# A change to a kernel

A Trainium2 kernel in raw Bass. Each change is traced through the code before it is run; then its result is given, and at the end why.

## The inputs

From the reference program:

~~~python
kernel_name = 'mk_dlrm_tower_d1_rec_r8_65f806'
~~~

The reference program's inputs, by name, type and shape:

~~~text
dense_ctx: float32 [512, 16]
ids: int32 [512, 8]
tbl_0: float32 [12500, 1024]
tbl_1: float32 [1250, 1024]
tbl_2: float32 [1000, 1024]
tbl_3: float32 [12500, 1024]
tbl_4: float32 [1000, 1024]
tbl_5: float32 [1250, 1024]
tbl_6: float32 [1250, 1024]
tbl_7: float32 [1250, 1024]
W_top1: float32 [1040, 512]
b_top1: float32 [512]
W_top2: float32 [512, 256]
b_top2: float32 [256]
W_top3: float32 [256, 1]
L0_rec_Wn1: float32 [1024, 1024]
L0_rec_bn1: float32 [1024]
L0_rec_Wn2: float32 [1024, 1024]
L0_rec_bn2: float32 [1024]
L0_rec_Wa1: float32 [2048, 1024]
L0_rec_ba1: float32 [1024]
L0_rec_Wa2: float32 [1024, 1024]
L0_rec_ba2: float32 [1024]
L0_rec_Wo1: float32 [2048, 1024]
L0_rec_bo1: float32 [1024]
L0_rec_Wo2: float32 [1024, 1024]
L0_rec_bo2: float32 [1024]
L0_rec_not_idx: int32 [2]
L0_rec_and_pairs: int32 [2, 2]
L0_rec_or_pairs: int32 [1, 2]
~~~

## The kernel

This version passes the check below. Parts that the changes do not touch are left out, as marked.

~~~python
from contextlib import ExitStack
import concourse.bass as bass
from concourse import mybir
P = 128
F32 = mybir.dt.float32
F32R = mybir.dt.float32r
I32 = mybir.dt.int32
ALU = mybir.AluOpType
ACT = mybir.ActivationFunctionType
AX = mybir.AxisListType
SCRATCH = 4096
N_NAT = 6
N_RAW = 4
N_SPLIT = 2
KG = 4
N_SLOTS = 8
def logic_tower(nc, dense, ids, fields, table, first_row, Wn1, Wn2, Wa1, Wa2, Wo1, Wo2, Wt1, Wt2, bias_rows, out):
    B, NF = ids.shape
    H = Wn1.shape[0]
    ND = dense.shape[1]
    T1, T2 = Wt1.shape[1], Wt2.shape[1]
    BT, KT = B // P, H // P
    M1, M2 = T1 // P, T2 // P
    N_BIAS = bias_rows.shape[0]
    assert B == 512 and KT == 2 * KG and M1 == KG and NF == 8 and ND <= P
    S_NOT1, S_NOT2, S_AND1, S_OR1, S_MIX, S_TOP1 = (n * KT for n in range(6))
    S_TOP2 = S_TOP1 + M1
    S_Y = S_TOP2 + M2
    G_NOT1, G_NOT2, G_AND1 = 0, 2 * KT, 4 * KT
    G_OR1, G_MIX, G_TOP1 = G_AND1 + 4 * KT, G_AND1 + 8 * KT, G_AND1 + 12 * KT
# ... lines 31 to 33 left out
    C_W3 = C_T2 + M2
    assert N_BIAS == C_W3 + M2
    U_REM = N_SLOTS * BT
    ring = [u % N_NAT for u in range(2 * BT)] + [u % BT for u in range(2 * BT)]
    ring += [(u + BT) % N_NAT for u in range(4 * BT)]
    nat_use = [ring[:u + 1].count(ring[u]) for u in range(U_REM)]
    nat_prior = [max((v for v in range(u) if ring[v] == ring[u]), default=None) for u in range(U_REM)]
    with ExitStack() as ctx:
        def sb(name, shape, dt):
            return ctx.enter_context(nc.sbuf_tensor(name, shape, dt))
        def sem(name):
            return ctx.enter_context(nc.semaphore(name))
# ... lines 46 to 49 left out
        nat = sb("nat", [P, N_NAT, H], F32)
        w_raw = sb("w_raw", [P, N_RAW, KG, P], F32)
        w_hi = sb("w_hi", [P, N_SPLIT, KG, P], F32R)
        w_lo = sb("w_lo", [P, N_SPLIT, KG, P], F32R)
        ident = sb("ident", [P, P], F32)
        bias = sb("bias", [P, N_BIAS], F32)
        mix_bias = sb("mix_bias", [P, KT], F32)
        rows_i = sb("rows_i", [P, BT, N_SLOTS], I32)
        field_rows_i = sb("field_rows_i", [P, BT, NF], I32)
        rem_e = sb("rem_e", [P, NF], F32)
        rem_t = sb("rem_t", [P, 2], F32)
        one_by_count = sb("one_by_count", [P, 1], F32)
        flags = sb("flags", [P, 2, N_SLOTS], I32)
        rem_rows = tanh_out[:, 0, :, :].rearrange("p k b -> p (k b)").rearrange("p (t h) -> p t h", t=BT)
        rem_sum = tanh_out[:, 1, :, :].rearrange("p k b -> p (k b)").rearrange("p (t h) -> p t h", t=BT)
        setup = and_hidden[:, :, :].rearrange("p k b -> p (k b)")
        used = [0]
        def scratch(n, dt=F32):
            at, used[0] = used[0], used[0] + n
            v = setup[:, at:at + n]
            return v if dt == F32 else v.bitcast(dt)
        ids_i = scratch(BT * NF, I32).rearrange("p (t f) -> p t f", t=BT)
        ids_f = scratch(BT * NF).rearrange("p (t f) -> p t f", t=BT)
# ... lines 73 to 75 left out
        first_f = scratch(NF)
        field_no_i = scratch(NF, I32)
        field_no = scratch(NF)
        is_field = scratch(N_SLOTS * NF).rearrange("p (s f) -> p s f", s=N_SLOTS)
        picked = scratch(BT * N_SLOTS * NF).rearrange("p (t s f) -> p t s f", t=BT, s=N_SLOTS)
        rows_f = scratch(BT * N_SLOTS).rearrange("p (t s) -> p t s", t=BT)
        is_not = scratch(3 * N_SLOTS).rearrange("p (a s) -> p a s", a=3)
        paired = scratch(NF)
        remains = scratch(NF)
# ... lines 85 to 91 left out
        TAIL_W, TAIL_X = KT - 2, KT - 1
        top_out = tanh_out[:, 1, 0:M2, :]
        y_row = tanh_out[0:1, 1, M2, :]
        mm = ctx.enter_context(nc.psum_tensor("mm", [P, 2, 2, B], F32))
        tp = ctx.enter_context(nc.psum_tensor("tp", [P, 2, KT, P], F32))
        rem_dram = nc.dram_tensor("rem_dram", [P, BT, H], F32, kind="Internal").ap()
        ids_in = sem("ids_in")
        fields_in = sem("fields_in")
        first_in = sem("first_in")
        bias_in = sem("bias_in")
        dense_in = sem("dense_in")
        dense_w_in = sem("dense_w_in")
        nat_in = [sem(f"nat_in{n}") for n in range(N_NAT)]
        rem_in = [sem(f"rem_in{n}") for n in range(BT)]
        raw_in = [sem(f"raw_in{n}") for n in range(N_RAW)]
        const_made = sem("const_made")
        setup_step = sem("setup_step")
        rows_ready = sem("rows_ready")
# ... lines 110 to 114 left out
        rem_back = sem("rem_back")
# ... lines 116 to 120 left out
        w_ready = sem("w_ready")
        w_used = sem("w_used")
        transposed = sem("transposed")
        fill_hi = sem("fill_hi")
        filled = sem("filled")
        pair_hi = sem("pair_hi")
        pair_lo = sem("pair_lo")
# ... lines 128 to 133 left out
        evacuated = sem("evacuated")
# ... lines 135 to 139 left out
        def _(sp):
            def granule(w, k_tile, m, g, q):
                if not (isinstance(g, int) and g < N_RAW):
                    sp.wait_ge(w_ready, g - N_RAW + 1)
                src = w[k_tile * P:(k_tile + KG) * P, bass.ds(m * P, P)].rearrange("(k p) n -> p k n", p=P)
                sp.dma_start(w_raw[:, q, :, :], src).then_inc(raw_in[q], 16)
            def two_steps(parts, g0, i):
                for n in range(2 * len(parts)):
                    half, part = divmod(n, len(parts))
                    w, k_tile = parts[part]
                    granule(w, k_tile, i * 2 + half, i * (2 * len(parts)) + (g0 + n), (g0 + n) % N_RAW)
            not1 = [(Wn1, 0), (Wn1, KG)]
            two_steps(not1, G_NOT1, 0)
            with sp.Fori(1, KT // 2) as i:
                two_steps(not1, G_NOT1, i)
            with sp.Fori(0, KT // 2) as i:
                two_steps([(Wn2, 0), (Wn2, KG)], G_NOT2, i)
            with sp.Fori(0, KT // 2) as i:
                two_steps([(Wa1, n * KG) for n in range(4)], G_AND1, i)
            with sp.Fori(0, KT // 2) as i:
                two_steps([(Wo1, n * KG) for n in range(4)], G_OR1, i)
            with sp.Fori(0, KT // 2) as i:
                two_steps([(Wa2, 0), (Wa2, KG), (Wo2, 0), (Wo2, KG)], G_MIX, i)
            with sp.Fori(0, M1 // 2) as i:
                two_steps([(Wt1, 0), (Wt1, KG)], G_TOP1, i)
            for m in range(M2):
                granule(Wt2, 0, m, G_TOP2 + m, (G_TOP2 + m) % N_RAW)
            sp.wait_ge(y_ready, 1)
            sp.dma_start(out.rearrange("b o -> o b"), y_row).then_inc(stored, 16)
            sp.wait_ge(stored, 16)
        @block.gpsimd
        def _(pool):
            pool.iota(field_no_i, pattern=[[1, NF]], base=0, channel_multiplier=0).then_inc(const_made, 1)
            pool.memset(ident[:, :], 0.0).then_inc(const_made, 1)
            pool.memset(rem_sum, 0.0).then_inc(const_made, 1)
            pool.wait_ge(const_made, 3)
            pool.affine_select(out=ident[:, :], in_=ident[:, :], compare_op=ALU.not_equal, fill=1.0, base=0,
                               pattern=[[-1, P]], channel_multiplier=1).then_inc(const_made, 1)
            def gather(u):
                slot, bt = divmod(u, BT)
                if nat_prior[u] is not None:
                    pool.wait_ge(transposed, nat_prior[u] + 1)
                pool.indirect_dma_start(
                    nat[:, ring[u], :], None, table,
                    bass.IndirectOffsetOnAxis(ap=rows_i[:, bt, slot:slot + 1], axis=0)
                ).then_inc(nat_in[ring[u]], 16)
            pool.wait_ge(rows_ready, 1)
            for u in range(2 * BT):
                gather(u)
            pool.wait_ge(rows_ready, 2)
            for f in range(NF):
                for bt in range(BT):
                    if f:
                        pool.wait_ge(rem_used, (f - 1) * BT + bt + 1)
                    pool.indirect_dma_start(
                        rem_rows[:, bt, :], None, table,
                        bass.IndirectOffsetOnAxis(ap=field_rows_i[:, bt, f:f + 1], axis=0)
                    ).then_inc(rem_in[bt], 16)
            pool.wait_ge(rem_used, NF * BT)
            pool.dma_start(rem_dram, rem_sum).then_inc(rem_stored, 16)
            for u in range(2 * BT, U_REM):
                gather(u)
            pool.wait_ge(transposed, U_REM)
            pool.wait_ge(rem_stored, 16)
            pool.dma_start(nat[:, 0:BT, :], rem_dram).then_inc(rem_back, 16)
            pool.memset(nat[:, BT:BT + 2, 0:B], 0.0).then_inc(tail_zeroed, 1)
            pool.wait_ge(tail_zeroed, 1)
            pool.dma_start(dense_nat[:, :, 0:ND], dense.rearrange("(t p) d -> p t d", p=P)).then_inc(dense_in, 16)
            pool.dma_start(dense_w[0:ND, :], Wt1[H:H + ND, :]).then_inc(dense_w_in, 16)
        @block.tensor
        def _(pe):
            def transpose_rows(u, i=0):
                if u < U_REM:
                    pe.wait_ge(nat_in[ring[u]], i * 16 + 16 * nat_use[u])
                    buf = ring[u]
                else:
                    pe.wait_ge(rem_back, 16)
                    buf = u - U_REM
                if u >= 2:
                    pe.wait_ge(filled, i * BT + (u - 1))
                for k in range(KT):
                    last = pe.transpose(tp[:, u % 2, k, :], nat[:, buf, k * P:(k + 1) * P], ident[:, :])
                last.then_inc(transposed, 1)
            def products(bank, wh, wl, x, k, first, last):
                for j, buf in enumerate(x):
                    pe.matmul(bank[:, j, :], wh, x_hi[:, buf, k, :], start=first, stop=False)
                    pe.matmul(bank[:, j, :], wh, x_lo[:, buf, k, :], start=False, stop=False)
                for j, buf in enumerate(x):
                    ins = pe.matmul(bank[:, j, :], wl, x_hi[:, buf, k, :], start=False, stop=last)
                return ins
            def step(t, g, parity, operands, before=None, after=None, q0=0, dense_m=None):
                bank = mm[:, parity, :, :]
                pe.wait_ge(evacuated, t - 1) if not (isinstance(t, int) and t < 2) else None
                if dense_m is not None:
                    pe.wait_ge(tail_ready, 2)
                    cols = slice(dense_m * P, (dense_m + 1) * P)
                    products(bank, x_hi[:, 1, TAIL_W, cols], x_lo[:, 1, TAIL_W, cols], (1,), TAIL_X, True, False)
                n = sum(size for _, size in operands)
                tiles = [(x, k) for x, size in operands for k in range(size)]
                for at, (x, k) in enumerate(tiles):
                    if at % KG == 0:
                        pe.wait_ge(w_ready, g + at // KG + 1)
                    if before and at in before:
                        pe.wait_ge(*before[at])
                    q = (q0 + at // KG) % N_SPLIT
                    ins = products(bank, w_hi[:, q, at % KG, :], w_lo[:, q, at % KG, :], x, k,
                                   at == 0 and dense_m is None, at == n - 1)
                    if at % KG == KG - 1:
                        ins.then_inc(w_used, 1)
                    if after and at in after:
                        transpose_rows(after[at])
            def stage(t0, g0, operands, first, last, before=None):
                granules = sum(size for _, size in operands) // KG
                with pe.Fori(first, last) as i:
                    for half in range(2):
                        step(i * 2 + (t0 + half), i * (2 * granules) + (g0 + half * granules), half, operands, before)
            pe.wait_ge(bias_in, 16)
            pe.wait_ge(const_made, 4)
            pe.transpose(mm[:, 0, 0, 0:N_BIAS], bias_raw[0:N_BIAS, :], ident[0:N_BIAS, 0:N_BIAS]).then_inc(bias_turned, 1)
            for u in range(BT):
                transpose_rows(u)
            pe.wait_ge(bias_ready, 1)
            for x in range(2):
                pe.wait_ge(filled, (x + 1) * BT)
                for k in range(KT):
                    q, kk = divmod(k, KG)
                    pe.wait_ge(w_ready, q + 1)
                    ins = products(mm[:, 0, x:x + 1, :], w_hi[:, q, kk, :], w_lo[:, q, kk, :], (x,), k,
                                   k == 0, k == KT - 1)
                    if x == 1 and kk == KG - 1:
                        ins.then_inc(w_used, 1)
                    if x == 0 and k % 2 == 0:
                        transpose_rows(BT + k // 2)
            nots = [((0, 1), KT)]
            step(1, G_NOT1 + 2, 1, nots)
            stage(S_NOT1, G_NOT1, nots, 1, KT // 2)
            with pe.Fori(0, 2) as i:
                for n in range(BT):
                    step(i * BT + (S_NOT2 + n), i * (2 * BT) + (G_NOT2 + 2 * n), n % 2, [((2, 3), KT)],
                         {KT - 1: (evacuated, S_NOT2)})
                    transpose_rows(2 * BT + n, i)
            pairs = [((0, 1), KT), ((2, 3), KT)]
            before = {k: (pair_lo, 2 * k + 2) for k in range(KT)} | {KT: (filled, 6 * BT)}
            step(S_AND1, G_AND1, 0, pairs, before, after={k: 4 * BT + k for k in range(KT)})
            step(S_AND1 + 1, G_AND1 + 4, 1, pairs)
            stage(S_AND1, G_AND1, pairs, 1, KT // 2 - 1)
            step(S_OR1 - 2, G_OR1 - 8, 0, pairs)
            step(S_OR1 - 1, G_OR1 - 4, 1, pairs, after={KT + k: 6 * BT + k for k in range(KT)})
            stage(S_OR1, G_OR1, [((0,), KT), ((1,), KT)], 0, KT // 2,
                  {0: (filled, 7 * BT), KT: (filled, 8 * BT)})
            mixed = [((2,), KT), ((3,), KT)]
            before = {KT - 1: (and_ready, KT), 2 * KT - 1: (evacuated, S_MIX)}
            step(S_MIX, G_MIX, 0, mixed, before, after={KT + 2 * n: U_REM + n for n in range(BT)})
            pe.wait_ge(dense_in, 16)
            pe.wait_ge(filled, U_REM + BT - 1)
            for bt in range(BT):
                last = pe.transpose(tp[:, 0, bt, :], dense_nat[:, bt, :], ident[:, :])
            last.then_inc(tail_turned, 1)
            step(S_MIX + 1, G_MIX + 4, 1, mixed, before)
            stage(S_MIX, G_MIX, mixed, 1, KT // 2, before)
# ... lines 300 to 308 left out
        def column(c, m):
            return bias[:, bass.ds(m + c, 1)]
        def tile(t, m):
            return t[:, bass.ds(m, 1), :].rearrange("p k b -> p (k b)")
        @block.scalar
        def _(act):
            act.dma_start(ids_i, ids.rearrange("(t p) f -> p t f", p=P)).then_inc(ids_in, 16)
            act.dma_start(fields_i, fields.partition_broadcast(P)).then_inc(fields_in, 16)
            act.dma_start(first_i, first_row.partition_broadcast(P)).then_inc(first_in, 16)
            act.dma_start(bias_raw[0:N_BIAS, :], bias_rows).then_inc(bias_in, 16)
            def split(c, i=0, per=0):
                g = i * per + c
                act.wait_ge(raw_in[c % N_RAW], i * (16 * (per // N_RAW)) + 16 * (c // N_RAW + 1))
                if c >= N_SPLIT:
                    act.wait_ge(w_used, g - N_SPLIT + 1)
                act.activation(w_hi[:, c % N_SPLIT, :, :], w_raw[:, c % N_RAW, :, :], ACT.Copy).then_inc(w_hi_ready, 1)
            def fill(u, buf):
                slot, bt = divmod(u, BT)
                to = x_hi[:, buf, :, bt * P:(bt + 1) * P]
                act.wait_ge(transposed, u + 1)
                if slot < 2:
                    act.activation(to, tp[:, u % 2, :, :], ACT.Copy).then_inc(fill_hi, 1)
                    return
                if slot < 4:
                    with act.If(is_not_field[slot] == 0):
                        act.activation(to, tp[:, u % 2, :, :], ACT.Copy).then_inc(fill_hi, 1)
                    with act.Else():
                        act.sem_inc(fill_hi, 1)
                    return
                with act.If(is_not_field[slot] == 0):
                    act.activation(to, tp[:, u % 2, :, :], ACT.Copy).then_inc(fill_hi, 1)
                with act.Else():
                    of = tanh_out[:, bass.ds(which_not[slot], 1), :, bt * P:(bt + 1) * P]
                    act.activation(to, of.rearrange("p a k b -> p (a k) b"), ACT.Copy).then_inc(fill_hi, 1)
            def to_hidden(bufs, c):
                def evac(m, t, parity):
                    n = len(bufs)
                    for j in range(n):
# ... lines 347 to 354 left out
            def not2_evac(m, t, parity):
                act.wait_ge(rem_stored, 16)
                for j in range(2):
                    last = act.activation(tile(tanh_out[:, j, :, :], m), mm[:, parity, j, :], ACT.Tanh,
                                          bias=column(C_N2, m))
                last.then_inc(evac_act, 1)
                act.wait_ge(evac_act, t + 1)
                for buf in range(2):
                    with act.If(is_not_field[2 + buf] == 1):
                        of = tanh_out[:, bass.ds(which_not[2 + buf], 1), m, :]
                        act.activation(x_hi[:, buf, m, :], of.rearrange("p a b -> p (a b)"), ACT.Copy).then_inc(pair_hi, 1)
                    with act.Else():
                        act.sem_inc(pair_hi, 1)
            def and_evac(m, t, parity):
                act.activation(tile(and_hidden, m), mm[:, parity, 0, :], ACT.Relu, bias=column(C_A1, m))
                act.activation(mm[:, parity, 1, :], mm[:, parity, 1, :], ACT.Relu,
                               bias=column(C_A1, m)).then_inc(evac_act, 1)
            def or_evac(m, t, parity):
                act.activation(tile(x_hi[:, 2, :, :], m), tile(and_hidden, m), ACT.Copy).then_inc(and_hi, 1)
                to_hidden((3,), C_O1)(m, t, parity)
# ... lines 375 to 378 left out
            def step(i, half, t0, g0, granules, evac):
                per = 2 * granules
                c = g0 + half * granules
                for n in range(2, granules + 2):
                    split(c + n, i, per)
                act.wait_ge(w_used, i * per + c + granules)
                evac(i * 2 + half, i * 2 + (t0 + half), half)
            def stage(t0, g0, granules, evac, first=0, last=KT // 2):
                with act.Fori(first, last) as i:
                    for half in range(2):
                        step(i, half, t0, g0, granules, evac)
# ... lines 390 to 398 left out
            for m in range(KT):
                c = G_NOT2 + 2 * m
                split(c + 2)
                split(c + 3)
                act.wait_ge(w_used, c + 2)
                not2_evac(m, S_NOT2 + m, m % 2)
                fill(2 * BT + m, m // BT)
            for u in range(4 * BT, 5 * BT):
                fill(u, 2)
            split(G_AND1 + 2)
            for u in range(5 * BT, 6 * BT):
                fill(u, 3)
            for n in range(3, 6):
                split(G_AND1 + n)
            act.wait_ge(w_used, G_AND1 + 4)
            and_evac(0, S_AND1, 0)
            step(0, 1, S_AND1, G_AND1, 4, and_evac)
            stage(S_AND1, G_AND1, 4, and_evac, 1, KT // 2 - 1)
            step(KT // 2 - 1, 0, S_AND1, G_AND1, 4, and_evac)
            split(G_OR1 - 2)
            split(G_OR1 - 1)
            act.wait_ge(w_used, G_OR1 - 2)
            for u in range(6 * BT, 7 * BT):
                fill(u, 0)
# ... lines 423 to 449 left out
        def _(dve):
            done = [0]
            def link(ins):
                done[0] += 1
                ins.then_inc(setup_step, 1)
                dve.wait_ge(setup_step, done[0])
            dve.wait_ge(fields_in, 16)
            dve.wait_ge(const_made, 3)
            dve.tensor_copy(fields_f, fields_i).then_inc(setup_step, 1)
            dve.tensor_copy(field_no, field_no_i).then_inc(setup_step, 1)
            dve.wait_ge(ids_in, 16)
            dve.wait_ge(first_in, 16)
            dve.tensor_copy(ids_f, ids_i).then_inc(setup_step, 1)
            done[0] = 3
            link(dve.tensor_copy(first_f, first_i))
            dve.tensor_tensor(ids_f, ids_f, first_f.unsqueeze(1).to_broadcast([P, BT, NF]), ALU.add).then_inc(setup_step, 1)
            done[0] = 5
            link(dve.tensor_tensor(is_field, fields_f.unsqueeze(2).to_broadcast([P, N_SLOTS, NF]),
                                   field_no.unsqueeze(1).to_broadcast([P, N_SLOTS, NF]), ALU.is_equal))
            for bt in range(BT):
                last = dve.tensor_tensor(picked[:, bt, :, :], is_field,
                                         ids_f[:, bt, :].unsqueeze(1).to_broadcast([P, N_SLOTS, NF]), ALU.mult)
            link(last)
            link(dve.tensor_reduce(rows_f, picked, AX.X, ALU.add))
            dve.tensor_copy(rows_i[:, :, :], rows_f).then_inc(rows_ready, 1)
            dve.tensor_copy(field_rows_i[:, :, :], ids_f).then_inc(rows_ready, 1)
            link(dve.tensor_reduce(paired, is_field[:, 2:N_SLOTS, :].rearrange("p s f -> p f s"), AX.X, ALU.max))
            link(dve.tensor_scalar(remains, paired, -1.0, 1.0, ALU.mult, ALU.add))
            link(dve.tensor_reduce(other[:, 0:1], remains, AX.X, ALU.add))
            link(dve.tensor_scalar(other[:, 0:1], other[:, 0:1], float((N_SLOTS - 2) // 2), None, ALU.add))
            dve.reciprocal(one_by_count[:, :], other[:, 0:1]).then_inc(setup_step, 1)
            done[0] += 1
            link(dve.tensor_tensor(no_not, is_field[:, 0, :], is_field[:, 1, :], ALU.max))
# ... lines 483 to 500 left out
            dve.scalar_tensor_tensor(mix_bias[:, :], bias[:, C_A2:C_A2 + KT], 2.0, bias[:, C_O2:C_O2 + KT],
                                     ALU.mult, ALU.add).then_inc(bias_ready, 1)
            def split(c, i=0, per=0):
                dve.wait_ge(w_hi_ready, i * per + c + 1)
                dve.tensor_tensor(w_lo[:, c % N_SPLIT, :, :], w_raw[:, c % N_RAW, :, :],
                                  w_hi[:, c % N_SPLIT, :, :].bitcast(F32), ALU.subtract).then_inc(w_ready, 1)
            def fill(u, buf):
                slot, bt = divmod(u, BT)
                cols = slice(bt * P, (bt + 1) * P)
                to, hi = x_lo[:, buf, :, cols], x_hi[:, buf, :, cols].bitcast(F32)
                dve.wait_ge(fill_hi, u + 1)
                if slot < 2:
                    dve.tensor_tensor(to, tp[:, u % 2, :, :], hi, ALU.subtract).then_inc(filled, 1)
                    return
                if slot < 4:
                    with dve.If(is_not_field[slot] == 0):
                        dve.tensor_tensor(to, tp[:, u % 2, :, :], hi, ALU.subtract).then_inc(filled, 1)
                    with dve.Else():
                        dve.sem_inc(filled, 1)
                    return
                with dve.If(is_not_field[slot] == 0):
                    dve.tensor_tensor(to, tp[:, u % 2, :, :], hi, ALU.subtract).then_inc(filled, 1)
                with dve.Else():
                    of = tanh_out[:, bass.ds(which_not[slot], 1), :, cols].rearrange("p a k b -> p (a k) b")
                    dve.tensor_tensor(to, of, hi, ALU.subtract).then_inc(filled, 1)
            def lo_part(buf, m, src):
                return dve.tensor_tensor(tile(x_lo[:, buf, :, :], m), src,
                                         tile(x_hi[:, buf, :, :], m).bitcast(F32), ALU.subtract)
            def to_hidden(bufs):
                def evac(m, t, parity):
                    dve.wait_ge(evac_act, t + 1)
                    for j, buf in enumerate(bufs):
                        last = lo_part(buf, m, mm[:, parity, j, :])
                    last.then_inc(evacuated, 1)
                return evac
            def not2_evac(m, t, parity):
                dve.wait_ge(evac_act, t + 1)
                dve.sem_inc(evacuated, 1)
                for buf in range(2):
                    dve.wait_ge(pair_hi, 2 * m + buf + 1)
                    with dve.If(is_not_field[2 + buf] == 1):
                        of = tanh_out[:, bass.ds(which_not[2 + buf], 1), m, :]
                        dve.tensor_tensor(x_lo[:, buf, m, :], of.rearrange("p a b -> p (a b)"),
                                          x_hi[:, buf, m, :].bitcast(F32), ALU.subtract).then_inc(pair_lo, 1)
                    with dve.Else():
                        dve.sem_inc(pair_lo, 1)
            def and_evac(m, t, parity):
                dve.wait_ge(evac_act, t + 1)
                dve.tensor_tensor(tile(and_hidden, m), tile(and_hidden, m), mm[:, parity, 1, :],
                                  ALU.add).then_inc(evacuated, 1)
# ... lines 551 to 567 left out
            def mix_used(m):
                return m * 4 + (G_MIX + 4)
            def step(i, half, t0, g0, granules, evac):
                per = 2 * granules
                c = g0 + half * granules
                for n in range(2, granules + 2):
                    split(c + n, i, per)
                evac(i * 2 + half, i * 2 + (t0 + half), half)
            def stage(t0, g0, granules, evac, first=0, last=KT // 2):
                with dve.Fori(first, last) as i:
                    for half in range(2):
                        step(i, half, t0, g0, granules, evac)
            def not1_evac(m, t, parity):
# ... lines 581 to 583 left out
                for bt in range(BT):
                    dve.wait_ge(rem_in[bt], m * 16 + 16)
                    dve.scalar_tensor_tensor(rem_sum[:, bt, :], rem_rows[:, bt, :], rem_e[:, bass.ds(m, 1)],
                                             rem_sum[:, bt, :], ALU.mult, ALU.add).then_inc(rem_used, 1)
            split(0)
            split(1)
# ... lines 590 to 593 left out
            stage(S_NOT1, G_NOT1, 2, not1_evac, 1)
            is_not_field = {s: dve.value_load(flags[0:1, 0, s:s + 1], min_val=0, max_val=1) for s in range(2, N_SLOTS)}
            which_not = {s: dve.value_load(flags[0:1, 1, s:s + 1], min_val=0, max_val=1) for s in range(2, N_SLOTS)}
            for m in range(KT):
                split(G_NOT2 + 2 * m + 2)
                split(G_NOT2 + 2 * m + 3)
                not2_evac(m, S_NOT2 + m, m % 2)
                fill(2 * BT + m, m // BT)
            for u in range(4 * BT, 5 * BT):
                fill(u, 2)
            split(G_AND1 + 2)
            for u in range(5 * BT, 6 * BT):
                fill(u, 3)
            for n in range(3, 6):
                split(G_AND1 + n)
            and_evac(0, S_AND1, 0)
            step(0, 1, S_AND1, G_AND1, 4, and_evac)
            stage(S_AND1, G_AND1, 4, and_evac, 1, KT // 2 - 1)
            step(KT // 2 - 1, 0, S_AND1, G_AND1, 4, and_evac)
            split(G_OR1 - 2)
            split(G_OR1 - 1)
            for u in range(6 * BT, 7 * BT):
                fill(u, 0)
            split(G_OR1)
            for u in range(7 * BT, 8 * BT):
                fill(u, 1)
            split(G_OR1 + 1)
            and_evac(KT - 1, S_OR1 - 1, 1)
            dve.wait_ge(evacuated, S_OR1)
            stage(S_OR1, G_OR1, 4, or_evac)
            split(G_MIX + 2)
            split(G_MIX + 3)
            dve.wait_ge(evacuated, S_MIX)
            for bt in range(BT):
                u = U_REM + bt
                part = tanh_out[:, 0, :, bt * P:(bt + 1) * P]
                dve.wait_ge(transposed, u + 1)
                dve.tensor_tensor(part, part, tp[:, u % 2, :, :], ALU.add).then_inc(filled, 1)
            split(G_MIX + 4)
            split(G_MIX + 5)
            dve.wait_ge(filled, U_REM + BT)
            mix_evac(0, S_MIX, 0)
            dve.wait_ge(tail_hi, 1)
            dve.tensor_tensor(x_lo[:, 1, TAIL_X, :], tp[:, 0, 0:BT, :].rearrange("p t b -> p (t b)"),
                              x_hi[:, 1, TAIL_X, :].bitcast(F32), ALU.subtract).then_inc(tail_ready, 1)
            dve.wait_ge(tail_hi, 2)
            dve.tensor_tensor(x_lo[:, 1, TAIL_W, :], dense_w, x_hi[:, 1, TAIL_W, :].bitcast(F32),
# ... lines 641 to 648 left out
def kernel(dense_ctx, ids, tbl_0, tbl_1, tbl_2, tbl_3, tbl_4, tbl_5, tbl_6, tbl_7, W_top1, b_top1, W_top2, b_top2,
# ... lines 650 to 653 left out
    from concourse.bass_utils import run_bass_kernel_spmd
    tables = [tbl_0, tbl_1, tbl_2, tbl_3, tbl_4, tbl_5, tbl_6, tbl_7]
    sizes = [t.shape[0] for t in tables]
    arrays = {
        "dense": dense_ctx,
        "ids": ids,
        "fields": np.concatenate([np.ravel(L0_rec_not_idx), np.ravel(np.transpose(L0_rec_and_pairs)),
                                  np.ravel(L0_rec_or_pairs)]),
        "table": np.concatenate(tables),
        "first_row": np.array([sum(sizes[:n]) for n in range(len(sizes))], np.int32),
        "Wn1": L0_rec_Wn1, "Wn2": L0_rec_Wn2, "Wa1": L0_rec_Wa1, "Wa2": L0_rec_Wa2,
        "Wo1": L0_rec_Wo1, "Wo2": L0_rec_Wo2, "Wt1": W_top1, "Wt2": W_top2,
# ... lines 666 to 670 left out
    aps = {k: nc.dram_tensor(k, v.shape, mybir.dt.from_np(v.dtype), kind="ExternalInput").ap()
           for k, v in arrays.items()}
    out = nc.dram_tensor("out", (ids.shape[0], 1), F32, kind="ExternalOutput").ap()
# ... lines 674 to 676 left out
~~~

## The check

Each version is built for the chip and then run in the instruction-level simulator with its race detector on. The run must end, and the outputs must be finite and agree with the reference within bounds. A version can fail by a data race, a semaphore race, a deadlock, NaN or inf, wrong values, a read of memory that it has not written, or a refusal by the build. The simulator fills memory that was never written with NaN and refuses most reads of bytes that still belong to an earlier tile.

## Change 1, to the kernel above

~~~diff
--- before.py
+++ after.py
@@ -14,6 +14,9 @@
 N_SPLIT = 2
 KG = 4
 N_SLOTS = 8
+N_TURNED = 6
+Q = 4
+R = P // Q
 def logic_tower(nc, dense, ids, fields, table, first_row, Wn1, Wn2, Wa1, Wa2, Wo1, Wo2, Wt1, Wt2, bias_rows, out):
     B, NF = ids.shape
     H = Wn1.shape[0]
@@ -34,10 +37,8 @@
     C_W3 = C_T2 + M2
     assert N_BIAS == C_W3 + M2
     U_REM = N_SLOTS * BT
-    ring = [u % N_NAT for u in range(2 * BT)] + [u % BT for u in range(2 * BT)]
-    ring += [(u + BT) % N_NAT for u in range(4 * BT)]
-    nat_use = [ring[:u + 1].count(ring[u]) for u in range(U_REM)]
-    nat_prior = [max((v for v in range(u) if ring[v] == ring[u]), default=None) for u in range(U_REM)]
+    U_PAIR = 2 * BT
+    X_USES = [sum(u % N_NAT == n for u in range(U_PAIR)) for n in range(N_NAT)]
     with ExitStack() as ctx:
         def sb(name, shape, dt):
             return ctx.enter_context(nc.sbuf_tensor(name, shape, dt))
@@ -54,7 +55,8 @@
         ident = sb("ident", [P, P], F32)
         bias = sb("bias", [P, N_BIAS], F32)
         mix_bias = sb("mix_bias", [P, KT], F32)
-        rows_i = sb("rows_i", [P, BT, N_SLOTS], I32)
+        rows_i = sb("rows_i", [P, BT, 2], I32)
+        quarter_rows = sb("quarter_rows", [P, BT * Q, N_SLOTS - 2], I32)
         field_rows_i = sb("field_rows_i", [P, BT, NF], I32)
         rem_e = sb("rem_e", [P, NF], F32)
         rem_t = sb("rem_t", [P, 2], F32)
@@ -77,8 +79,13 @@
         field_no_i = scratch(NF, I32)
         field_no = scratch(NF)
         is_field = scratch(N_SLOTS * NF).rearrange("p (s f) -> p s f", s=N_SLOTS)
-        picked = scratch(BT * N_SLOTS * NF).rearrange("p (t s f) -> p t s f", t=BT, s=N_SLOTS)
-        rows_f = scratch(BT * N_SLOTS).rearrange("p (t s) -> p t s", t=BT)
+        picked = scratch(BT * 2 * NF).rearrange("p (t s f) -> p t s f", t=BT, s=2)
+        rows_f = scratch(BT * 2).rearrange("p (t s) -> p t s", t=BT)
+        quadrant = scratch(1)
+        q_ids_i = scratch(BT * Q * NF, I32).rearrange("p (t f) -> p t f", f=NF)
+        q_ids_f = scratch(BT * Q * NF).rearrange("p (t f) -> p t f", f=NF)
+        q_picked = scratch(BT * Q * (N_SLOTS - 2) * NF).rearrange("p (t s f) -> p t s f", f=NF, s=N_SLOTS - 2)
+        q_rows_f = scratch(BT * Q * (N_SLOTS - 2)).rearrange("p (t s) -> p t s", s=N_SLOTS - 2)
         is_not = scratch(3 * N_SLOTS).rearrange("p (a s) -> p a s", a=3)
         paired = scratch(NF)
         remains = scratch(NF)
@@ -94,10 +101,21 @@
         y_row = tanh_out[0:1, 1, M2, :]
         mm = ctx.enter_context(nc.psum_tensor("mm", [P, 2, 2, B], F32))
         tp = ctx.enter_context(nc.psum_tensor("tp", [P, 2, KT, P], F32))
+        quarters = table.rearrange("r (i c) -> (r i) c", i=Q)
+        def raw_buf(u):
+            return u % 2
+        def turned_buf(u):
+            n = (u - U_PAIR) % N_TURNED
+            if n >= N_TURNED - 2:
+                return tp[:, n - (N_TURNED - 2), :, :]
+            return nat[:, 2 + n, :].rearrange("p (k b) -> p k b", k=KT)
+        def by_tile(rows):
+            return rows.rearrange("p (c k) -> p k c", k=KT)
         rem_dram = nc.dram_tensor("rem_dram", [P, BT, H], F32, kind="Internal").ap()
         ids_in = sem("ids_in")
         fields_in = sem("fields_in")
         first_in = sem("first_in")
+        q_ids_in = sem("q_ids_in")
         bias_in = sem("bias_in")
         dense_in = sem("dense_in")
         dense_w_in = sem("dense_w_in")
@@ -121,6 +139,7 @@
         w_ready = sem("w_ready")
         w_used = sem("w_used")
         transposed = sem("transposed")
+        turned = sem("turned")
         fill_hi = sem("fill_hi")
         filled = sem("filled")
         pair_hi = sem("pair_hi")
@@ -154,7 +173,9 @@
                 two_steps(not1, G_NOT1, i)
             with sp.Fori(0, KT // 2) as i:
                 two_steps([(Wn2, 0), (Wn2, KG)], G_NOT2, i)
-            with sp.Fori(0, KT // 2) as i:
+            for n in range(8):
+                granule(Wa1, (n // 4 * 2 + n % 2) * KG, n // 2 % 2, G_AND1 + n, (G_AND1 + n) % N_RAW)
+            with sp.Fori(1, KT // 2) as i:
                 two_steps([(Wa1, n * KG) for n in range(4)], G_AND1, i)
             with sp.Fori(0, KT // 2) as i:
                 two_steps([(Wo1, n * KG) for n in range(4)], G_OR1, i)
@@ -175,31 +196,39 @@
             pool.wait_ge(const_made, 3)
             pool.affine_select(out=ident[:, :], in_=ident[:, :], compare_op=ALU.not_equal, fill=1.0, base=0,
                                pattern=[[-1, P]], channel_multiplier=1).then_inc(const_made, 1)
-            def gather(u):
+            def gather(rows, tab, index, signal):
+                pool.indirect_dma_start(rows, None, tab,
+                                        bass.IndirectOffsetOnAxis(ap=index, axis=0)).then_inc(signal, 16)
+            def gather_quarters(u):
                 slot, bt = divmod(u, BT)
-                if nat_prior[u] is not None:
-                    pool.wait_ge(transposed, nat_prior[u] + 1)
-                pool.indirect_dma_start(
-                    nat[:, ring[u], :], None, table,
-                    bass.IndirectOffsetOnAxis(ap=rows_i[:, bt, slot:slot + 1], axis=0)
-                ).then_inc(nat_in[ring[u]], 16)
+                if u < U_PAIR + 2:
+                    pool.wait_ge(transposed, U_PAIR)
+                else:
+                    pool.wait_ge(turned, u - U_PAIR - 1)
+                for g in range(Q):
+                    n = bt * Q + g
+                    gather(nat[:, raw_buf(u), g * (H // Q):(g + 1) * (H // Q)], quarters,
+                           quarter_rows[:, n, slot - 2:slot - 1], nat_in[raw_buf(u)])
             pool.wait_ge(rows_ready, 1)
-            for u in range(2 * BT):
-                gather(u)
-            pool.wait_ge(rows_ready, 2)
+            for u in range(U_PAIR):
+                slot, bt = divmod(u, BT)
+                if u >= N_NAT:
+                    pool.wait_ge(transposed, u - N_NAT + 1)
+                gather(nat[:, u % N_NAT, :], table, rows_i[:, bt, slot:slot + 1], nat_in[u % N_NAT])
+            pool.wait_ge(rows_ready, 3)
             for f in range(NF):
                 for bt in range(BT):
                     if f:
                         pool.wait_ge(rem_used, (f - 1) * BT + bt + 1)
-                    pool.indirect_dma_start(
-                        rem_rows[:, bt, :], None, table,
-                        bass.IndirectOffsetOnAxis(ap=field_rows_i[:, bt, f:f + 1], axis=0)
-                    ).then_inc(rem_in[bt], 16)
+                    gather(rem_rows[:, bt, :], table, field_rows_i[:, bt, f:f + 1], rem_in[bt])
+                if f == 0:
+                    gather_quarters(U_PAIR)
+                    gather_quarters(U_PAIR + 1)
             pool.wait_ge(rem_used, NF * BT)
             pool.dma_start(rem_dram, rem_sum).then_inc(rem_stored, 16)
-            for u in range(2 * BT, U_REM):
-                gather(u)
-            pool.wait_ge(transposed, U_REM)
+            for u in range(U_PAIR + 2, U_REM):
+                gather_quarters(u)
+            pool.wait_ge(filled, U_REM)
             pool.wait_ge(rem_stored, 16)
             pool.dma_start(nat[:, 0:BT, :], rem_dram).then_inc(rem_back, 16)
             pool.memset(nat[:, BT:BT + 2, 0:B], 0.0).then_inc(tail_zeroed, 1)
@@ -208,18 +237,19 @@
             pool.dma_start(dense_w[0:ND, :], Wt1[H:H + ND, :]).then_inc(dense_w_in, 16)
         @block.tensor
         def _(pe):
-            def transpose_rows(u, i=0):
-                if u < U_REM:
-                    pe.wait_ge(nat_in[ring[u]], i * 16 + 16 * nat_use[u])
-                    buf = ring[u]
-                else:
-                    pe.wait_ge(rem_back, 16)
-                    buf = u - U_REM
+            def transpose_rows(rows, n):
+                for k in range(KT):
+                    last = pe.transpose(tp[:, n % 2, k, :], by_tile(rows)[:, k, :], ident[:, :])
+                last.then_inc(transposed, 1)
+            def transpose_not(u):
+                pe.wait_ge(nat_in[u % N_NAT], 16 * (u // N_NAT + 1))
                 if u >= 2:
-                    pe.wait_ge(filled, i * BT + (u - 1))
-                for k in range(KT):
-                    last = pe.transpose(tp[:, u % 2, k, :], nat[:, buf, k * P:(k + 1) * P], ident[:, :])
-                last.then_inc(transposed, 1)
+                    pe.wait_ge(filled, u - 1)
+                transpose_rows(nat[:, u % N_NAT, :], u)
+            def transpose_rem(bt):
+                pe.wait_ge(rem_back, 16)
+                pe.wait_ge(filled, U_REM + max(bt - 1, 0))
+                transpose_rows(nat[:, bt, :], bt)
             def products(bank, wh, wl, x, k, first, last):
                 for j, buf in enumerate(x):
                     pe.matmul(bank[:, j, :], wh, x_hi[:, buf, k, :], start=first, stop=False)
@@ -247,7 +277,7 @@
                     if at % KG == KG - 1:
                         ins.then_inc(w_used, 1)
                     if after and at in after:
-                        transpose_rows(after[at])
+                        transpose_rem(after[at])
             def stage(t0, g0, operands, first, last, before=None):
                 granules = sum(size for _, size in operands) // KG
                 with pe.Fori(first, last) as i:
@@ -257,7 +287,7 @@
             pe.wait_ge(const_made, 4)
             pe.transpose(mm[:, 0, 0, 0:N_BIAS], bias_raw[0:N_BIAS, :], ident[0:N_BIAS, 0:N_BIAS]).then_inc(bias_turned, 1)
             for u in range(BT):
-                transpose_rows(u)
+                transpose_not(u)
             pe.wait_ge(bias_ready, 1)
             for x in range(2):
                 pe.wait_ge(filled, (x + 1) * BT)
@@ -269,27 +299,31 @@
                     if x == 1 and kk == KG - 1:
                         ins.then_inc(w_used, 1)
                     if x == 0 and k % 2 == 0:
-                        transpose_rows(BT + k // 2)
+                        transpose_not(BT + k // 2)
             nots = [((0, 1), KT)]
             step(1, G_NOT1 + 2, 1, nots)
             stage(S_NOT1, G_NOT1, nots, 1, KT // 2)
-            with pe.Fori(0, 2) as i:
-                for n in range(BT):
-                    step(i * BT + (S_NOT2 + n), i * (2 * BT) + (G_NOT2 + 2 * n), n % 2, [((2, 3), KT)],
-                         {KT - 1: (evacuated, S_NOT2)})
-                    transpose_rows(2 * BT + n, i)
-            pairs = [((0, 1), KT), ((2, 3), KT)]
-            before = {k: (pair_lo, 2 * k + 2) for k in range(KT)} | {KT: (filled, 6 * BT)}
-            step(S_AND1, G_AND1, 0, pairs, before, after={k: 4 * BT + k for k in range(KT)})
-            step(S_AND1 + 1, G_AND1 + 4, 1, pairs)
-            stage(S_AND1, G_AND1, pairs, 1, KT // 2 - 1)
-            step(S_OR1 - 2, G_OR1 - 8, 0, pairs)
-            step(S_OR1 - 1, G_OR1 - 4, 1, pairs, after={KT + k: 6 * BT + k for k in range(KT)})
+            stage(S_NOT2, G_NOT2, [((2, 3), KT)], 0, KT // 2, {KT - 1: (evacuated, S_NOT2)})
+            for n in range(4):
+                half, parity = divmod(n, 2)
+                if half == 0:
+                    pe.wait_ge(evacuated, S_AND1 + parity - 1)
+                elif parity == 0:
+                    pe.wait_ge(filled, U_PAIR + 4 * BT)
+                for k in range(KT):
+                    g, kk = G_AND1 + 2 * n + k // KG, k % KG
+                    pe.wait_ge(w_ready, g + 1) if kk == 0 else None
+                    pe.wait_ge(pair_lo, 2 * k + 2) if n == 0 else None
+                    ins = products(mm[:, parity, :, :], w_hi[:, g % N_SPLIT, kk, :], w_lo[:, g % N_SPLIT, kk, :],
+                                   (2 * half, 2 * half + 1), k, half == 0 and k == 0, half == 1 and k == KT - 1)
+                    if kk == KG - 1:
+                        ins.then_inc(w_used, 1)
+            stage(S_AND1, G_AND1, [((0, 1), KT), ((2, 3), KT)], 1, KT // 2)
             stage(S_OR1, G_OR1, [((0,), KT), ((1,), KT)], 0, KT // 2,
-                  {0: (filled, 7 * BT), KT: (filled, 8 * BT)})
+                  {0: (filled, U_REM - BT), KT: (filled, U_REM)})
             mixed = [((2,), KT), ((3,), KT)]
             before = {KT - 1: (and_ready, KT), 2 * KT - 1: (evacuated, S_MIX)}
-            step(S_MIX, G_MIX, 0, mixed, before, after={KT + 2 * n: U_REM + n for n in range(BT)})
+            step(S_MIX, G_MIX, 0, mixed, before, after={KT + 2 * n: n for n in range(BT)})
             pe.wait_ge(dense_in, 16)
             pe.wait_ge(filled, U_REM + BT - 1)
             for bt in range(BT):
@@ -316,6 +350,9 @@
             act.dma_start(fields_i, fields.partition_broadcast(P)).then_inc(fields_in, 16)
             act.dma_start(first_i, first_row.partition_broadcast(P)).then_inc(first_in, 16)
             act.dma_start(bias_raw[0:N_BIAS, :], bias_rows).then_inc(bias_in, 16)
+            for i in range(Q):
+                act.dma_start(q_ids_i[i * R:(i + 1) * R, :, :],
+                              ids.rearrange("(t r) f -> r t f", r=R)).then_inc(q_ids_in, 16)
             def split(c, i=0, per=0):
                 g = i * per + c
                 act.wait_ge(raw_in[c % N_RAW], i * (16 * (per // N_RAW)) + 16 * (c // N_RAW + 1))
@@ -325,18 +362,19 @@
             def fill(u, buf):
                 slot, bt = divmod(u, BT)
                 to = x_hi[:, buf, :, bt * P:(bt + 1) * P]
-                act.wait_ge(transposed, u + 1)
                 if slot < 2:
+                    act.wait_ge(transposed, u + 1)
                     act.activation(to, tp[:, u % 2, :, :], ACT.Copy).then_inc(fill_hi, 1)
                     return
+                act.wait_ge(turned, u - U_PAIR + 1)
                 if slot < 4:
                     with act.If(is_not_field[slot] == 0):
-                        act.activation(to, tp[:, u % 2, :, :], ACT.Copy).then_inc(fill_hi, 1)
+                        act.activation(to, turned_buf(u), ACT.Copy).then_inc(fill_hi, 1)
                     with act.Else():
                         act.sem_inc(fill_hi, 1)
                     return
                 with act.If(is_not_field[slot] == 0):
-                    act.activation(to, tp[:, u % 2, :, :], ACT.Copy).then_inc(fill_hi, 1)
+                    act.activation(to, turned_buf(u), ACT.Copy).then_inc(fill_hi, 1)
                 with act.Else():
                     of = tanh_out[:, bass.ds(which_not[slot], 1), :, bt * P:(bt + 1) * P]
                     act.activation(to, of.rearrange("p a k b -> p (a k) b"), ACT.Copy).then_inc(fill_hi, 1)
@@ -402,17 +440,21 @@
                 split(c + 3)
                 act.wait_ge(w_used, c + 2)
                 not2_evac(m, S_NOT2 + m, m % 2)
-                fill(2 * BT + m, m // BT)
-            for u in range(4 * BT, 5 * BT):
-                fill(u, 2)
+                for u in range(U_PAIR + 2 * m, U_PAIR + 2 * m + 2) if m < BT else ():
+                    fill(u, u // BT - 2)
+            fill(16, 2), fill(17, 2), fill(18, 2), fill(19, 2)
             split(G_AND1 + 2)
-            for u in range(5 * BT, 6 * BT):
-                fill(u, 3)
-            for n in range(3, 6):
+            fill(20, 3), fill(21, 3)
+            split(G_AND1 + 3)
+            fill(22, 3), fill(23, 3)
+            for n in range(4, 7):
                 split(G_AND1 + n)
-            act.wait_ge(w_used, G_AND1 + 4)
+            act.wait_ge(w_used, G_AND1 + 6)
             and_evac(0, S_AND1, 0)
-            step(0, 1, S_AND1, G_AND1, 4, and_evac)
+            for n in range(7, 10):
+                split(G_AND1 + n)
+            act.wait_ge(w_used, G_AND1 + 8)
+            and_evac(1, S_AND1 + 1, 1)
             stage(S_AND1, G_AND1, 4, and_evac, 1, KT // 2 - 1)
             step(KT // 2 - 1, 0, S_AND1, G_AND1, 4, and_evac)
             split(G_OR1 - 2)
@@ -466,13 +508,23 @@
             done[0] = 5
             link(dve.tensor_tensor(is_field, fields_f.unsqueeze(2).to_broadcast([P, N_SLOTS, NF]),
                                    field_no.unsqueeze(1).to_broadcast([P, N_SLOTS, NF]), ALU.is_equal))
-            for bt in range(BT):
-                last = dve.tensor_tensor(picked[:, bt, :, :], is_field,
-                                         ids_f[:, bt, :].unsqueeze(1).to_broadcast([P, N_SLOTS, NF]), ALU.mult)
-            link(last)
+            link(dve.tensor_tensor(picked, is_field[:, 0:2, :].unsqueeze(1).to_broadcast([P, BT, 2, NF]),
+                                   ids_f.unsqueeze(2).to_broadcast([P, BT, 2, NF]), ALU.mult))
             link(dve.tensor_reduce(rows_f, picked, AX.X, ALU.add))
             dve.tensor_copy(rows_i[:, :, :], rows_f).then_inc(rows_ready, 1)
             dve.tensor_copy(field_rows_i[:, :, :], ids_f).then_inc(rows_ready, 1)
+            NS = N_SLOTS - 2
+            dve.wait_ge(q_ids_in, 16 * Q)
+            for i in range(Q):
+                dve.memset(quadrant[i * R:(i + 1) * R, :], float(i)).then_inc(setup_step, 1)
+            done[0] += Q
+            link(dve.tensor_copy(q_ids_f, q_ids_i))
+            link(dve.tensor_tensor(q_ids_f, q_ids_f, first_f.unsqueeze(1).to_broadcast([P, BT * Q, NF]), ALU.add))
+            link(dve.tensor_tensor(q_picked, is_field[:, 2:N_SLOTS, :].unsqueeze(1).to_broadcast([P, BT * Q, NS, NF]),
+                                   q_ids_f.unsqueeze(2).to_broadcast([P, BT * Q, NS, NF]), ALU.mult))
+            link(dve.tensor_reduce(q_rows_f, q_picked, AX.X, ALU.add))
+            dve.tensor_scalar(quarter_rows[:, :, :], q_rows_f, float(Q), quadrant[:, 0:1], ALU.mult,
+                              ALU.add).then_inc(rows_ready, 1)
             link(dve.tensor_reduce(paired, is_field[:, 2:N_SLOTS, :].rearrange("p s f -> p f s"), AX.X, ALU.max))
             link(dve.tensor_scalar(remains, paired, -1.0, 1.0, ALU.mult, ALU.add))
             link(dve.tensor_reduce(other[:, 0:1], remains, AX.X, ALU.add))
@@ -504,6 +556,13 @@
                 dve.wait_ge(w_hi_ready, i * per + c + 1)
                 dve.tensor_tensor(w_lo[:, c % N_SPLIT, :, :], w_raw[:, c % N_RAW, :, :],
                                   w_hi[:, c % N_SPLIT, :, :].bitcast(F32), ALU.subtract).then_inc(w_ready, 1)
+            def turn(u):
+                n = u - U_PAIR
+                dve.wait_ge(nat_in[raw_buf(u)], 16 * X_USES[raw_buf(u)] + 16 * Q * (n // 2 + 1))
+                if n >= N_TURNED:
+                    dve.wait_ge(filled, u - N_TURNED + 1)
+                dve.transpose(turned_buf(u).rearrange("p k (g r) -> p g k r", g=Q),
+                              nat[:, raw_buf(u), :].rearrange("p (g c k) -> p g k c", g=Q, k=KT)).then_inc(turned, 1)
             def fill(u, buf):
                 slot, bt = divmod(u, BT)
                 cols = slice(bt * P, (bt + 1) * P)
@@ -514,12 +573,12 @@
                     return
                 if slot < 4:
                     with dve.If(is_not_field[slot] == 0):
-                        dve.tensor_tensor(to, tp[:, u % 2, :, :], hi, ALU.subtract).then_inc(filled, 1)
+                        dve.tensor_tensor(to, turned_buf(u), hi, ALU.subtract).then_inc(filled, 1)
                     with dve.Else():
                         dve.sem_inc(filled, 1)
                     return
                 with dve.If(is_not_field[slot] == 0):
-                    dve.tensor_tensor(to, tp[:, u % 2, :, :], hi, ALU.subtract).then_inc(filled, 1)
+                    dve.tensor_tensor(to, turned_buf(u), hi, ALU.subtract).then_inc(filled, 1)
                 with dve.Else():
                     of = tanh_out[:, bass.ds(which_not[slot], 1), :, cols].rearrange("p a k b -> p (a k) b")
                     dve.tensor_tensor(to, of, hi, ALU.subtract).then_inc(filled, 1)
@@ -594,28 +653,41 @@
             stage(S_NOT1, G_NOT1, 2, not1_evac, 1)
             is_not_field = {s: dve.value_load(flags[0:1, 0, s:s + 1], min_val=0, max_val=1) for s in range(2, N_SLOTS)}
             which_not = {s: dve.value_load(flags[0:1, 1, s:s + 1], min_val=0, max_val=1) for s in range(2, N_SLOTS)}
+            turn_at = [(8, 9), (10, 11), (12, 13), (14, 15), (16, 17), (18, 19), (20,), (21,)]
             for m in range(KT):
                 split(G_NOT2 + 2 * m + 2)
                 split(G_NOT2 + 2 * m + 3)
                 not2_evac(m, S_NOT2 + m, m % 2)
-                fill(2 * BT + m, m // BT)
-            for u in range(4 * BT, 5 * BT):
-                fill(u, 2)
+                for u in turn_at[m]:
+                    turn(u)
+                for u in range(U_PAIR + 2 * m, U_PAIR + 2 * m + 2) if m < BT else ():
+                    fill(u, u // BT - 2)
+            fill(16, 2), fill(17, 2)
+            turn(22)
+            fill(18, 2), fill(19, 2)
             split(G_AND1 + 2)
-            for u in range(5 * BT, 6 * BT):
-                fill(u, 3)
-            for n in range(3, 6):
+            turn(23)
+            fill(20, 3), fill(21, 3)
+            split(G_AND1 + 3)
+            fill(22, 3), fill(23, 3)
+            for n in range(4, 7):
                 split(G_AND1 + n)
             and_evac(0, S_AND1, 0)
-            step(0, 1, S_AND1, G_AND1, 4, and_evac)
-            stage(S_AND1, G_AND1, 4, and_evac, 1, KT // 2 - 1)
-            step(KT // 2 - 1, 0, S_AND1, G_AND1, 4, and_evac)
+            for n in range(7, 10):
+                split(G_AND1 + n)
+            and_evac(1, S_AND1 + 1, 1)
+            turn(24)
+            for m in range(2, KT - 1):
+                step(m // 2, m % 2, S_AND1, G_AND1, 4, and_evac)
+                turn(23 + m)
             split(G_OR1 - 2)
             split(G_OR1 - 1)
-            for u in range(6 * BT, 7 * BT):
-                fill(u, 0)
+            fill(24, 0), fill(25, 0)
+            turn(30)
+            fill(26, 0), fill(27, 0)
             split(G_OR1)
-            for u in range(7 * BT, 8 * BT):
+            turn(31)
+            for u in range(28, 32):
                 fill(u, 1)
             split(G_OR1 + 1)
             and_evac(KT - 1, S_OR1 - 1, 1)
@@ -625,10 +697,9 @@
             split(G_MIX + 3)
             dve.wait_ge(evacuated, S_MIX)
             for bt in range(BT):
-                u = U_REM + bt
                 part = tanh_out[:, 0, :, bt * P:(bt + 1) * P]
-                dve.wait_ge(transposed, u + 1)
-                dve.tensor_tensor(part, part, tp[:, u % 2, :, :], ALU.add).then_inc(filled, 1)
+                dve.wait_ge(transposed, U_PAIR + bt + 1)
+                dve.tensor_tensor(part, part, tp[:, bt % 2, :, :], ALU.add).then_inc(filled, 1)
             split(G_MIX + 4)
             split(G_MIX + 5)
             dve.wait_ge(filled, U_REM + BT)
@@ -654,12 +725,13 @@
     from concourse.bass_utils import run_bass_kernel_spmd
     tables = [tbl_0, tbl_1, tbl_2, tbl_3, tbl_4, tbl_5, tbl_6, tbl_7]
     sizes = [t.shape[0] for t in tables]
+    H_TILES = tbl_0.shape[1] // P
     arrays = {
         "dense": dense_ctx,
         "ids": ids,
         "fields": np.concatenate([np.ravel(L0_rec_not_idx), np.ravel(np.transpose(L0_rec_and_pairs)),
                                   np.ravel(L0_rec_or_pairs)]),
-        "table": np.concatenate(tables),
+        "table": np.concatenate(tables).reshape(-1, H_TILES, P).transpose(0, 2, 1).reshape(-1, H_TILES * P),
         "first_row": np.array([sum(sizes[:n]) for n in range(len(sizes))], np.int32),
         "Wn1": L0_rec_Wn1, "Wn2": L0_rec_Wn2, "Wa1": L0_rec_Wa1, "Wa2": L0_rec_Wa2,
         "Wo1": L0_rec_Wo1, "Wo2": L0_rec_Wo2, "Wt1": W_top1, "Wt2": W_top2,
~~~

### Trace

1. Hunks in order.
- Constants `N_TURNED = 6`, `Q = 4`, `R = 32`. The `ring` tables go; `U_PAIR = 8` and `X_USES` come.
- `rows_i` shrinks to 2 slots, `quarter_rows` [P,16,6] is added, and the scratch pieces are re-cut with `quadrant` and the `q_*` views.
- `quarters`, `raw_buf`, `turned_buf`, `by_tile`; semaphores `q_ids_in`, `turned`.
- SP: the first eight Wa1 granules are reordered.
- Pool: quarter gathers into nat[0], nat[1]; the final wait is on `filled`.
- PE: `transpose_rows` now serves only units 0..7 and the remainder; NOT2 becomes a `stage`; the first two AND1 steps are interleaved.
- ACT: four ids DMAs; `fill` reads `turned_buf`; two fills per m; new split order.
- DVE: quarter index arithmetic, `turn`, new fill order, remainder waits renumbered.
- Host: table columns permuted.

2. Sizes. BT=4, KT=8, H=1024, U_REM=32. The host permutation puts original channel k*128+c at column c*8+k. `by_tile` reads "p (c k) -> p k c", which undoes that for units 0..7 and for the remainder, whose sum and DRAM copy keep the permuted order.

3. Does the 32x32 block transpose give the right matrix? Input view is [P,g=4,k=8,c=32] at strides 256, 1, 8; output view is [P,g,k,r] at strides 32, 128, 1. Output partition 32q+c, column g*32+r, tile k receives input partition 32q+r, group g, element (c,k). That input must be quarter q of batch row bt*128+g*32+r. The index is `q_rows_f*4 + quadrant`, with quadrant=q and q_ids column t=bt*4+g taken from `"(t r) f -> r t f"`, which is row t*32+r. `quarters` row 4*row+q holds columns q*256.., which are channels 32q+c. The layout matches. Per the Trainium skill's VectorE page a DVE transpose works in exactly such 32x32 blocks.

4. Legality. The transpose writes fp32, so its PSUM outputs in tp are 4-byte. Operands have three free dimensions. The memsets start at partitions 0, 32, 64, 96. `q_picked` broadcasts have three free dimensions each, and the skill's three 3-D patterns for tensor_tensor sit beside a separate channel count. Scratch grows by 905 elements: 64+8+1+128+128+768+96 less 288. Printed pieces total about 1,500 of the 4,096; lines 73-75 and 85-91 are left out. SBUF grows by 288 bytes (384-96); the exact total cannot be formed since some allocations are left out.

5. Setup counts. After `rows_f`, done is 8. Four memsets make 12, and the copy link waits for 13, covering `quadrant`. `q_ids_in` reaches 64 only when all four DMAs have landed. `rows_ready` goes 1, 2, 3 in DVE order; pool waits for 1 then 3, so every index is written first.

6. Pool. Units 6, 7 reuse nat[0], nat[1] after `transposed` 1, 2. Unit 8 waits for `transposed` 8. PE reaches 8 during the x=0 pass of NOT1, which needs no remainder sum, so placing this after f=0 blocks nothing. Unit 10 waits for `turned` 1, unit 11 for 2, unit 31 for 22: each frees its own raw buffer.
`turn(8)` waits nat_in[0] >= 32+64=96; `turn(10)` waits 160; `turn(31)` on nat_in[1] waits 32+768=800. All four partial gathers are covered, and no later gather to that buffer starts before its turn.

7. Reuse of the six turned buffers. `turn(u)` waits `filled` >= u-5. turn(14) at m=3 needs 9, given at m=0. turn(16),(17) need 11, 12; fills 8..15 end at m=3. turn(20),(21) need 15, 16. turn(22) needs 17, after fill 17. turn(23) needs 18. turn(24) needs 19; turns 25..29 need 20..24, after fill 23. turn(30) needs 25, after fill 25; turn(31) needs 26. No self-deadlock. ACT's read is covered because DVE's fill waits `fill_hi` >= u+1.

8. Could an Else `sem_inc` run past an unfinished earlier fill? The branch changes only between slots, for instance at 11->12 and at 15->16 (slot 4 always issues a real instruction). On ACT, `not2_evac` with its own `evac_act` wait stands between 11 and 12. On DVE, fill(12) waits for ACT's fill(12), which waits `turned` 5, completed behind fill(11)'s subtraction. Closed.

9. PSUM banks. tp[0] and tp[1] are two banks each. Units 12, 18, 24, 30 use tp[0]; 13, 19, 25, 31 use tp[1]. PE leaves tp alone from unit 7 to the remainder. While ACT reads unit 25 in tp[1], DVE may read tp[0]; turn(30) into tp[0] waits `filled` 25, past ACT's read of 24. No shared bank.

10. AND1 start. SP granules: n=0,1 are k-tiles 0,4 of m=0; 2,3 the same of m=1; 4,5 k-tiles 8,12 of m=0; 6,7 of m=1. PE groups n=0..3 take granules 2n, 2n+1 with parity 0,1,0,1 and operands (0,1),(0,1),(2,3),(2,3). Start falls at half 0, stop at half 1, each parity in its own two banks, so no start clears the other's bits. Bank waits are `evacuated` 15 and 16.
Are bufs 0,1 full before n=0? There is no wait on `filled`: besides the bank wait there are `pair_lo` and `w_ready` 33. The split giving 33 is at DVE m=7, after fills 8..15 at m<=3. Closed. Bufs 2,3 need `filled` 24.

11. Cross-engine order there (G=32). ACT split(G+2) needs w_used G+1, given by n=0; split(G+3) needs G+2. DVE turns 22, 23 use gathers released by `turned` 13, 14. ACT split(G+6) needs G+5, from n=2, which needs filled 24 and w_ready G+5. Evac 0 waits G+6 (n=2 ended); evac 1 waits G+8 (n=3 ended, w_ready G+8 given). Splits reach G+9, matching where `stage` from i=1 begins at G+10. DVE m=2..6 equals ACT's stage 1..2 plus step(3,0). PE's stage 1..3 replaces the last two explicit steps.

12. End. Pool waits `filled` 32 before overwriting nat: turn 31 and all fills precede it. transpose_rem waits 32, 32, 33, 34; bt=2 reuses tp[0] once bt=0 is added. Dense tail waits 35, again past bt=2. DVE waits `transposed` 9..12, matching 8+4. ACT's left-out lines are unchanged by the diff and are not guessed at.

13. Weighing: no count or layout failed. The riskiest access is the DVE transpose into nat[2..5] and tp with strided 4-D views; `dve.wait_ge(filled, u - N_TURNED + 1)` closes its reuse, and step 3 its values. The residual risk is the builder's treatment of those views. The forecast is that it passes.

Verdict before the run: it passes the check (chance of passing: 77 in 100).

### Result

The version passed the check.

## Why change 1 passed

A near version failed with a data race:

~~~text
RaceCondition: Serialization hazard (Pool instruction with Q7 core 2 writing SBUF partitions 32-47 then Pool instruction with Q7 core 0 writing SBUF partitions 32-47): the earlier instruction is Pool instruction #9 and engine Pool is only synchronized with Pool instructions through #8 when the current instruction issues; two Q7 cores both reading, or both writing, the same 16 SBUF partitions at the same time can corrupt data and hang the Pool engine (seen on trn2 hardware). Make the Pool engine wait for the earlier instruction's completion before it issues the current one.
Earlier instruction:
[cut]
~~~

From that version to this one:

~~~diff
--- before.py
+++ after.py
@@ -197,6 +197,4 @@
             pool.affine_select(out=ident[:, :], in_=ident[:, :], compare_op=ALU.not_equal, fill=1.0, base=0,
                                pattern=[[-1, P]], channel_multiplier=1).then_inc(const_made, 1)
-            for i in range(Q):
-                pool.memset(quadrant[i * R:(i + 1) * R, :], float(i)).then_inc(const_made, 1)
             def gather(rows, tab, index, signal):
                 pool.indirect_dma_start(rows, None, tab,
@@ -518,5 +516,7 @@
             NS = N_SLOTS - 2
             dve.wait_ge(q_ids_in, 16 * Q)
-            dve.wait_ge(const_made, 4 + Q)
+            for i in range(Q):
+                dve.memset(quadrant[i * R:(i + 1) * R, :], float(i)).then_inc(setup_step, 1)
+            done[0] += Q
             link(dve.tensor_copy(q_ids_f, q_ids_i))
             link(dve.tensor_tensor(q_ids_f, q_ids_f, first_f.unsqueeze(1).to_broadcast([P, BT * Q, NF]), ALU.add))
~~~

The likeliest break is who fills `quadrant`, one value per 32 partitions. Here DVE does it, with four `dve.memset(quadrant[i * R:(i + 1) * R, :], float(i))` that increment `setup_step`. `done[0] += Q` makes 12, and the `link` around the `q_ids_f` copy waits for 13, so all four have completed before `dve.tensor_scalar` reads `quadrant`.

The near version issued these memsets on Pool straight after `affine_select`, which covers all 128 partitions from start 0, so core 2 writes partitions 32-47. A memset starting at partition 32 gives those same partitions to core 0. That fits the message's core 2 then core 0. The earlier instruction #9 is likely `affine_select`: `pool.wait_ge(const_made, 3)` covers only the instructions before it, and Pool did not wait for `affine_select` before the memsets. The part of the message shown does not name the two instructions.

The deciding rule comes from the message: two Q7 cores writing the same 16 partitions need a wait between the instructions. The old `dve.wait_ge(const_made, 4 + Q)` held DVE, not Pool. In the passing version the remaining Pool compute instructions printed start at partition 0, keeping one core map.

Other risks close too: `turn` waits for all 64 increments of its four quarter gathers, and for `filled` before reusing a turned buffer.

On a chip. No chip run of this version is shown, and a pass in the simulator leaves that open.

The trace in hindsight. The forecast was right. Step 5 bears most on the near fault: it counts the four memsets into `setup_step` and finds the wait for 13, though it never compares them with Pool's core map. Steps 3, 6, 7 and 10 carry the rest, and their counts recompute. Step 4 is false in "Printed pieces total about 1,500": the printed scratch pieces sum to 1,385 (1,193 for the changed ones, 192 for the others). Step 4 could not total SBUF, because allocations are left out, and step 12 passed over ACT's left-out lines. The pass settles the doubt over the builder's handling of the strided `dve.transpose` views, and that the space fits.

To carry over. When small fills at start partitions 32, 64 or 96 are added to Pool beside an instruction starting at partition 0, check that Pool itself waits for the earlier one, since a wait on the consuming engine does not separate the Q7 cores.
